# A change to a kernel

A Trainium2 kernel in Tile for eight cores. Each change is traced through the code before it is run; then its result is given, and at the end why.

## The inputs

From the reference program:

~~~python
kernel_name = 'mk_seq_postln_d1_jaxref_r8_1ee1c7'
~~~

The reference program's inputs, by name, type and shape, before any split over the cores:

~~~text
L0_attn_x: bfloat16 [16, 256, 128]
L0_attn_Wq: bfloat16 [128, 128]
L0_attn_Wk: bfloat16 [128, 128]
L0_attn_Wv: bfloat16 [128, 128]
L0_attn_Wo: bfloat16 [128, 128]
L0_attn_bo: bfloat16 [128]
L0_ffn_ln1_g: bfloat16 [128]
L0_ffn_ln1_b: bfloat16 [128]
L0_ffn_ln2_g: bfloat16 [128]
L0_ffn_ln2_b: bfloat16 [128]
L0_ffn_wq: bfloat16 [128, 128]
L0_ffn_bq: bfloat16 [128]
L0_ffn_wk: bfloat16 [128, 128]
L0_ffn_bk: bfloat16 [128]
L0_ffn_wv: bfloat16 [128, 128]
L0_ffn_bv: bfloat16 [128]
L0_ffn_wo: bfloat16 [128, 128]
L0_ffn_bo: bfloat16 [128]
L0_ffn_gate_w: bfloat16 [128, 8]
L0_ffn_gate_b: bfloat16 [8]
L0_ffn_w1: bfloat16 [8, 128, 512]
L0_ffn_b1: bfloat16 [8, 512]
L0_ffn_w2: bfloat16 [8, 512, 128]
L0_ffn_b2: bfloat16 [8, 128]
~~~

## The kernel

This version passes the check below.

~~~python
import contextlib
import numpy as np
from concourse import mybir
BF = mybir.dt.bfloat16
FH = mybir.dt.float16
F32 = mybir.dt.float32
ACTF = mybir.ActivationFunctionType
ALU = mybir.AluOpType
AX = mybir.AxisListType
P = 128
EPS = 1e-5
SCALE = 8.0 ** -0.5
SHIFT = -32.0
BIG = 1e30
def input_shard_spec():
    return {"L0_attn_x": (("core_a", "core_b", "hbm"), None, None)}
def kernel(tc, ins, outs):
    nc = tc.nc
    a = lambda n: ins["L0_attn_" + n]
    f = lambda n: ins["L0_ffn_" + n]
    out = outs[0]
    with contextlib.ExitStack() as st:
        const = st.enter_context(tc.sbuf_pool(name="const", bufs=1))
        work = st.enter_context(tc.sbuf_pool(name="work", bufs=2))
        ppool = st.enter_context(tc.sbuf_pool(name="ppool", bufs=12))
        midp = st.enter_context(tc.sbuf_pool(name="midp", bufs=4))
        psS = st.enter_context(tc.psum_pool(name="psS", bufs=3))
        psO = st.enter_context(tc.psum_pool(name="psO", bufs=2))
        psG = st.enter_context(tc.psum_pool(name="psG", bufs=3))
        ctab = np.zeros((P, 12), np.float32)
        for p in range(P):
            ctab[p, (p // 8) % 4] = 1.0
        ctab[:, 4:12] = 8.0 - np.arange(8)
        ctab_d = nc.inline_tensor(ctab)
        identb = const.tile([P, P], BF, name="identb")
        identh = const.tile([P, P], FH, name="identh")
        for t in (identb, identh):
            nc.gpsimd.memset(t[:], 0.0)
            nc.gpsimd.affine_select(
                out=t[:], in_=t[:], compare_op=ALU.not_equal, fill=1.0, base=0, pattern=[[-1, P]], channel_multiplier=1
            )
        MASK_PE = (0,1,2,3)
        maskneg = const.tile([P, P], BF, name="maskneg")
        nc.gpsimd.memset(maskneg[:], 0.0)
        nc.gpsimd.affine_select(
            out=maskneg[:],
            in_=maskneg[:],
            compare_op=ALU.is_ge,
            fill=-BIG,
            base=0,
            pattern=[[1, P]],
            channel_multiplier=-1,
        )
        wz = const.tile([P, 512], BF, name="wz")
        nc.vector.memset(wz[:].bitcast(F32), 0.0)
        KTq = []
        for b in range(2):
            t = const.tile([P, 4, 256], FH, name=f"KTq{b}")
            nc.vector.memset(t[:].rearrange("p j k -> p (j k)").bitcast(F32), 0.0)
            KTq.append(t)
        x_sb = const.tile([P, 4, P], BF, name="x_sb")
        xv = a("x").rearrange("b (c p) d -> p b c d", p=P)
        nc.sync.dma_start(out=x_sb[:, 0:2, :], in_=xv[:, 0])
        W = {}
        ct = const.tile([P, 12], F32, name="ct")
        for nm, eng in (("Wq", nc.sync), ("Wk", nc.scalar), (None, nc.sync), ("Wv", nc.scalar)):
            if nm is None:
                eng.dma_start(out=ct[:], in_=ctab_d[:, :])
                continue
            W[nm] = const.tile([P, P], BF, name="W_" + nm)
            eng.dma_start(out=W[nm][:], in_=a(nm)[:, :])
        hm, ew = ct[:, 0:4], ct[:, 4:12]
        nc.sync.dma_start(out=x_sb[:, 2:4, :], in_=xv[:, 1])
        W["Wo"] = const.tile([P, P], BF, name="W_Wo")
        nc.sync.dma_start(out=W["Wo"][:], in_=a("Wo")[:, :])
        def row_bc(src, n, name, eng):
            t = const.tile([P, n], BF, name=name)
            eng.dma_start(out=t[:], in_=src.rearrange("(o n) -> o n", o=1).broadcast_to([P, n]))
            return t
        bo_bc = row_bc(a("bo"), P, "bo_bc", nc.sync)
        col = {}
        def ld_col(nm):
            col[nm] = const.tile([P, 1], BF, name="c_" + nm)
            nc.sync.dma_start(out=col[nm][:], in_=f(nm).rearrange("(p o) -> p o", o=1))
        ld_col("ln1_g")
        ld_col("ln1_b")
        for nm in ("wk", "wq", "wv", "wo"):
            W[nm] = const.tile([P, P], BF, name="W_" + nm)
            nc.sync.dma_start(out=W[nm][:], in_=f(nm)[:, :])
            if nm == "wk":
                ld_col("bk")
            if nm == "wq":
                ld_col("bq")
        bv_bc = row_bc(f("bv"), P, "bv_bc", nc.sync)
        bof_bc = row_bc(f("bo"), P, "bof_bc", nc.sync)
        ld_col("ln2_g")
        ld_col("ln2_b")
        gb_bc = row_bc(f("gate_b"), 8, "gb_bc", nc.sync)
        gw = const.tile([P, 8], BF, name="gw")
        nc.sync.dma_start(out=gw[:], in_=f("gate_w")[:, :])
        w1 = const.tile([P, 8, 512], BF, name="w1")
        w2 = const.tile([P, 8, 4, P], BF, name="w2")
        b2 = const.tile([8, P], BF, name="b2")
        V = {}
        for L in range(2):
            for b in range(2):
                V[L, b] = const.tile([P, 2, 16, 9], FH, name=f"V{L}{b}")
                nc.gpsimd.memset(V[L, b][:, :, :, 8:9], 1.0)
        ones = const.tile([P, P], BF, name="ones")
        nc.gpsimd.memset(ones[:], 1.0 / P)
        mhalf = const.tile([P, 4], F32, name="mhalf")
        nc.gpsimd.memset(mhalf[:], -0.5)
        nc.sync.dma_start(out=b2[:], in_=f("b2")[:, :])
        b1r = const.tile([32, P], BF, name="b1r")
        nc.sync.dma_start(out=b1r[:], in_=f("b1").rearrange("e (c f) -> (e c) f", f=P))
        for q in range(4):
            nc.sync.dma_start(out=w1[:, 2 * q : 2 * q + 2], in_=f("w1")[2 * q : 2 * q + 2].rearrange("e h f -> h e f"))
            nc.sync.dma_start(
                out=w2[:, 2 * q : 2 * q + 2], in_=f("w2")[2 * q : 2 * q + 2].rearrange("e (c f) h -> f e c h", f=P)
            )
        ohp = []
        for u in range(4):
            t = const.tile([P, P], BF, name=f"ohp{u}")
            nc.gpsimd.memset(t[:], 0.0)
            ohp.append(t)
        def mm(o, l, r, start=True, stop=True):
            nc.tensor.matmul(o, l, r, start=start, stop=stop, skip_group_check=True)
        def transposed(src, ident, dt, n):
            ps = psG.tile([P, n, P], dt, name="tp", tag="G")
            for t in range(n):
                nc.tensor.transpose(ps[:, t, :], src[:, t, :], ident[:])
            return ps[:].rearrange("p t q -> p (t q)")
        quad = [slice(32 * j, 32 * j + 32) for j in range(4)]
        QK = {}
        def qkv0(b, hT):
            QT = work.tile([P, 256], FH, name="QT", tag="QT")
            QTm = work.tile([P, 4, 256], FH, name="QTm", tag="QTm")
            pq = psG.tile([P, 256], F32, name="q", tag="G")
            mm(pq[:], W["Wq"][:], hT[:])
            pk = psG.tile([P, 256], F32, name="k", tag="G")
            mm(pk[:], W["Wk"][:], hT[:])
            nc.vector.tensor_copy(QT[:], pq[:])
            if b == 0:
                for j in range(4):
                    nc.scalar.activation(KTq[b][quad[j], j], pk[quad[j]], ACTF.Copy)
                for i in range(4):
                    nc.vector.tensor_scalar(QTm[:, i], QT[:], hm[:, i : i + 1], None, ALU.mult)
            else:
                KT = work.tile([P, 256], FH, name="KT", tag="KT")
                nc.vector.tensor_copy(KT[:], pk[:])
                nc.vector.tensor_copy(KTq[b][quad[0], 0], KT[quad[0]])
                for i in range(4):
                    nc.vector.tensor_scalar(QTm[:, i], QT[:], hm[:, i : i + 1], None, ALU.mult)
                for j in range(1, 4):
                    nc.vector.tensor_copy(KTq[b][quad[j], j], KT[quad[j]])
            QK[0, b] = (QTm, KTq[b])
            yield
            pv = psG.tile([P, 2, P], F32, name="vps", tag="G")
            for t in range(2):
                mm(pv[:, t], hT[:, t * P : (t + 1) * P], W["Wv"][:])
            nc.vector.tensor_copy(V[0, b][:, :, :, 0:8], pv[:].rearrange("p t (h d) -> p t h d", d=8))
            yield
        def qkv1(b, t, hT):
            if t == 0:
                QK[1, b] = (work.tile([P, 4, 256], FH, name="QTm1", tag="QTm1"), KTq[b])
            QTm = QK[1, b][0]
            ts = slice(t * P, (t + 1) * P)
            pqk = psG.tile([P, 2, P], F32, name="qk", tag="G")
            mm(pqk[:, 1], W["wk"][:], hT[:, ts])
            mm(pqk[:, 0], W["wq"][:], hT[:, ts])
            KT = work.tile([P, P], FH, name="KT1", tag="KT1")
            nc.vector.tensor_scalar(KT[:], pqk[:, 1], col["bk"][:], None, ALU.add)
            QT = work.tile([P, P], FH, name="QT1", tag="QT1")
            nc.vector.tensor_scalar(QT[:], pqk[:, 0], col["bq"][:], None, ALU.add)
            nc.vector.tensor_copy(KTq[b][quad[0], 0, ts], KT[quad[0]])
            for j in range(1, 4):
                nc.gpsimd.tensor_copy(KTq[b][quad[j], j, ts], KT[quad[j]])
            for i in range(4):
                nc.vector.tensor_scalar(QTm[:, i, ts], QT[:], hm[:, i : i + 1], None, ALU.mult)
            yield
            pv = psG.tile([P, P], F32, name="vps", tag="G")
            mm(pv[:], ones[:], bv_bc[:], stop=False)
            mm(pv[:], hT[:, ts], W["wv"][:], start=False)
            o_ap = V[1, b][:, t, :, 0:8]
            src = pv[:].rearrange("p (h d) -> p h d", d=8)
            if b == 0:
                nc.scalar.activation(o_ap, src, ACTF.Copy)
            else:
                nc.vector.tensor_copy(o_ap, src)
            yield
        recs = const.tile([P, 8, 16], F32, name="recs")
        nrec = [0]
        def normalize(O, nq):
            n0 = nrec[0]
            nrec[0] = (n0 + nq) % 8
            rec = recs[:, n0 : n0 + nq]
            nc.vector.reciprocal(rec, O[:, :, :, 8])
            ctx = work.tile([P, nq, P], FH, name="ctx", tag="ctx")
            for t in range(nq):
                nc.vector.tensor_tensor(
                    ctx[:, t].rearrange("p (h d) -> p h d", d=8),
                    O[:, t, :, 0:8],
                    rec[:, t].unsqueeze(2).broadcast_to([P, 16, 8]),
                    ALU.mult,
                )
            return ctx
        def proj_out(ret, ctx, n, wo, res, bias):
            ps = psG.tile([P, n, P], F32, name="po", tag="G")
            for t in range(n):
                mm(ps[:, t], *res(t), start=(t == 0), stop=False)
                mm(ps[:, t], ones[:], bias[:], start=False, stop=False)
            ctxT = work.tile([P, n * P], FH, name="ctxT", tag="ctxT")
            nc.vector.tensor_copy(ctxT[:], transposed(ctx, identh, FH, n))
            yield
            for t in range(n):
                mm(ps[:, t], ctxT[:, t * P : (t + 1) * P], wo[:], start=False)
            ret.append(ps)
            yield
        def ln_stats(y, n):
            mv = work.tile([P, n, 2], F32, name="mv", tag="mv")
            for t in range(n):
                bn = work.tile([P, 6], F32, name="bn", tag="bn")
                nc.vector.bn_stats(bn[:], y[:, t])
                nc.vector.bn_aggr(mv[:, t], bn[:])
            return mv
        def exps(S, **kw):
            Pt = ppool.tile([P, 4, P], BF, name="Pt", tag="Pt")
            nc.scalar.activation(Pt[:].rearrange("p c q -> p (c q)"), S[:], ACTF.Exp, scale=SCALE, **kw)
            return Pt
        def causal(v, pat):
            nc.gpsimd.affine_select(
                out=v, in_=v, compare_op=ALU.is_ge, fill=0.0, base=0, pattern=pat + [[1, P]], channel_multiplier=-1
            )
        OO, PP = {}, {}
        def S_step(s, part=None):
            L, v = divmod(s, 8) if s < 8 else (1, s - 8)
            u, j = divmod(v, 4)
            b = u if L == 0 else u // 2
            qt = u % 2
            QTm, Kq = QK[L, b]
            tiles = PP.setdefault(s, {})
            if L == 0:
                src = [(kt, q) for kt, q in ((0, 0), (0, 1), (1, 1))]
            else:
                src = [(kt, qt) for kt in range(2)]
            for n, (kt, q) in enumerate(src):
                if part is not None and n != part:
                    continue
                S = psS.tile([P, 512], F32, name="S", tag="S")
                on_pe = L == 0 and kt == q and s in MASK_PE
                if on_pe:
                    mm(S[:], identb[:], maskneg[:].unsqueeze(1).broadcast_to([P, 4, P]), stop=False)
                mm(S[:], Kq[:, j, kt * P : (kt + 1) * P], QTm[:, :, q * P : (q + 1) * P], start=not on_pe)
                if L == 0:
                    Pt = exps(S)
                    if kt == q and not on_pe:
                        causal(Pt[:], [[0, 4]])
                else:
                    Pt = exps(S, bias=SHIFT)
                tiles[n] = Pt
        def warm(rhs=None):
            rhs = wz[:] if rhs is None else rhs
            t = psS.tile([P, 512], F32, name="warm", tag="S")
            n = rhs.shape[-1]
            mm(t[:, 0:n], rhs[:, 0:P], rhs)
        def PV_step(s, part=None):
            L, v = divmod(s, 8) if s < 8 else (1, s - 8)
            u, j = divmod(v, 4)
            b = u if L == 0 else u // 2
            Vt = V[L, b]
            T = PP[s]
            for t in range(2) if L == 0 else range(1):
                if part is not None and t != part:
                    continue
                key = (0, u, t) if L == 0 else (1, u)
                if j == 0:
                    OO[key] = psO.tile([P, 1, 16, 9], F32, name="O", tag="O")
                O = OO[key]
                for i in range(4):
                    h = 4 * j + i
                    if L == 0 and t == 0:
                        mm(O[:, 0, h], T[0][:, i], Vt[:, 0, h])
                    else:
                        lo, hi = (1, 2) if L == 0 else (0, 1)
                        mm(O[:, 0, h], T[lo][:, i], Vt[:, 0, h], stop=False)
                        mm(O[:, 0, h], T[hi][:, i], Vt[:, 1, h], start=False)
        live = {}
        x1s, lows = [None] * 2, {}
        def stage_a(b):
            xT = work.tile([P, 256], BF, name="xT", tag="xT")
            live["x"] = xT[:]
            nc.vector.tensor_copy(xT[:], transposed(x_sb[:, 2 * b : 2 * b + 2], identb, BF, 2))
            yield
            yield from qkv0(b, xT)
        def stage_c(b, t):
            ctx = normalize(OO[0, b, t], 1)
            ret = []
            yield from proj_out(ret, ctx, 1, W["Wo"], lambda _: (identb[:], x_sb[:, 2 * b + t]), bo_bc)
            ps = ret[0]
            if t == 0:
                lows[b] = (
                    work.tile([P, 2, 2], F32, name="mvc", tag="mvc"),
                    work.tile([P, 2], F32, name="q", tag="q"),
                    work.tile([P, 2], F32, name="r", tag="r"),
                    work.tile([P, 2, P], FH, name="xh", tag="xh"),
                    work.tile([P, 256], FH, name="hT", tag="hT"),
                )
            mv, q, r, xh, hT = lows[b]
            bn = work.tile([P, 6], F32, name="bn", tag="bn")
            nc.vector.bn_stats(bn[:], ps[:, 0])
            nc.vector.bn_aggr(mv[:, t], bn[:])
            nc.vector.tensor_scalar(q[:, t : t + 1], mv[:, t, 1:2], 1.0 + EPS, EPS * EPS, ALU.mult, ALU.add)
            nc.gpsimd.tensor_tensor(r[:, t : t + 1], q[:, t : t + 1], mhalf[:, 0:1], ALU.pow)
            nc.vector.tensor_scalar(xh[:, t], ps[:, 0], mv[:, t, 0:1], r[:, t : t + 1], ALU.subtract, ALU.mult)
            ts = slice(t * P, (t + 1) * P)
            nc.vector.tensor_scalar(
                hT[:, ts],
                transposed(xh[:, t : t + 1], identh, FH, 1),
                col["ln1_g"][:],
                col["ln1_b"][:],
                ALU.mult,
                ALU.add,
            )
            live["xh"], live["hT"] = xh[:, t], hT[:, ts]
            yield
            yield from qkv1(b, t, hT)
        def stage_c2(b):
            mv, q, r, xh, _ = lows[b]
            r0 = work.tile([P, 2], F32, name="r0", tag="r0")
            nc.vector.tensor_scalar(r0[:], mv[:, :, 1], EPS, None, ALU.add)
            nc.gpsimd.tensor_tensor(r0[:], r0[:], mhalf[:, 0:2], ALU.pow)
            nc.gpsimd.tensor_tensor(r[:], r[:], q[:], ALU.mult)
            nc.gpsimd.tensor_tensor(r0[:], r0[:], r[:], ALU.mult)
            x1 = const.tile([P, 2, P], FH, name=f"x1_{b}")
            for t in range(2):
                (nc.vector if b == 0 else nc.gpsimd).tensor_scalar(x1[:, t], xh[:, t], r0[:, t : t + 1], None, ALU.mult)
            x1s[b] = x1
        def rstd(mv):
            r = work.tile([P, 1], F32, name="r2", tag="r2")
            nc.vector.tensor_scalar(r[:], mv[:, 0, 1:2], EPS, None, ALU.add)
            nc.gpsimd.tensor_tensor(r[:], r[:], mhalf[:, 0:1], ALU.pow)
            return r
        G = {}
        def stage_e(u):
            b, qt = u // 2, u % 2
            ctx = normalize(OO[1, u], 1)
            ret = []
            yield from proj_out(ret, ctx, 1, W["wo"], lambda t: (identh[:], x1s[b][:, qt]), bof_bc)
            ps = ret[0]
            mv = ln_stats(ps, 1)
            r = rstd(mv)
            xh = work.tile([P, 1, P], FH, name="xh2", tag="xh2")
            nc.vector.tensor_scalar(xh[:, 0], ps[:, 0], mv[:, 0, 0:1], r[:], ALU.subtract, ALU.mult)
            x12 = const.tile([P, P], FH, name=f"x12{u}")
            nc.vector.tensor_tensor(x12[:], ps[:, 0], x1s[b][:, qt], ALU.add)
            hT = const.tile([P, P], FH, name=f"h2T{u}")
            nc.vector.tensor_scalar(
                hT[:], transposed(xh, identh, FH, 1), col["ln2_g"][:], col["ln2_b"][:], ALU.mult, ALU.add
            )
            ohT = const.tile([P, P], BF, name=f"ohT{u}")
            G[u] = (hT, ohp[u], ohT, x12)
            yield
            lg = psG.tile([P, 8], F32, name="lgp", tag="G")
            mm(lg[:], ones[:], gb_bc[:], stop=False)
            mm(lg[:], hT[:], gw[:], start=False)
            mx = work.tile([P, 1], F32, name="mx", tag="mx")
            nc.vector.tensor_reduce(out=mx[:], in_=lg[:], axis=AX.X, op=ALU.max)
            cand = work.tile([P, 8], F32, name="cand", tag="cand")
            nc.vector.scalar_tensor_tensor(cand[:], lg[:], mx[:], ew, ALU.is_ge, ALU.mult)
            mx2 = work.tile([P, 1], F32, name="mx2", tag="mx2")
            nc.vector.tensor_reduce(out=mx2[:], in_=cand[:], axis=AX.X, op=ALU.max)
            nc.vector.tensor_scalar(ohp[u][:, 0:8], cand[:], mx2[:], None, ALU.is_equal)
            yield
            nc.vector.tensor_copy(ohT[:], transposed(ohp[u][:].unsqueeze(1), identb, BF, 1))
            yield
        ON_DVE = {0: (0, 2, 4, 6), 1: (0, 3, 6), 2: (0, 3, 6), 3: (0, 3, 6)}
        b1T = const.tile([P, 8, 4], F32, name="b1T")
        nb1 = const.tile([P, 8, 4], BF, name="nb1")
        b1b = const.tile([P, 8, 4], BF, name="b1b")
        cst = {}
        cstT = {}
        for k in (0, 1):
            cst[k] = const.tile([P, P], FH, name=f"cst{k}")
            nc.gpsimd.memset(cst[k][:], 0.0)
            cstT[k] = const.tile([P, 8], FH, name=f"cstT{k}")
            nc.gpsimd.memset(cstT[k][:], 0.0)
        def b1_consts():
            ps = psG.tile([P, 32], BF, name="b1ps", tag="G")
            nc.tensor.transpose(ps[:], b1r[:], identb[0:32, 0:32])
            nc.vector.tensor_copy(b1T[:].rearrange("p e c -> p (e c)"), ps[:])
            nc.gpsimd.tensor_copy(b1b[:], b1T[:])
            nc.gpsimd.tensor_scalar(nb1[:], b1T[:], -1.0, None, ALU.mult)
        def moe_consts():
            pc = psG.tile([P, 8], F32, name="pc", tag="G")
            for e in range(8):
                for fc in range(4):
                    mm(pc[:, e : e + 1], w2[:, e, fc], b1b[:, e, fc : fc + 1], start=(e + fc == 0), stop=(fc == 3))
            nc.vector.tensor_copy(cstT[0][:, 0:7:2], pc[:, 0:7:2])
            nc.vector.tensor_copy(cstT[1][:, 0:7:3], pc[:, 0:7:3])
            yield
            for k in (0, 1):
                pt = psG.tile([8, P], FH, name="pt", tag="G")
                nc.tensor.transpose(pt[:], cstT[k][:], identh[:])
                nc.vector.tensor_tensor(cst[k][0:8], pt[:], b2[:], ALU.add)
            yield
        yms = {}
        mids, Ys = {}, {}
        def Z_step(k):
            u, e = divmod(k, 8)
            hT = G[u][0]
            z = psS.tile([P, 512], F32, name="z", tag="S")[:].rearrange("p (c t) -> p c t", c=4)
            for fc in range(4):
                mm(z[:, fc], w1[:, e, fc * P : (fc + 1) * P], hT[:], start=(fc == 0))
            mid = midp.tile([P, 4, P], BF, name="mid", tag="mid")
            if e in ON_DVE[u]:
                nc.vector.tensor_tensor(mid[:], z, nb1[:, e].unsqueeze(2).broadcast_to([P, 4, P]), ALU.max)
            else:
                for fc in range(4):
                    nc.scalar.activation(mid[:, fc], z[:, fc], ACTF.Relu, bias=b1T[:, e, fc : fc + 1])
            mids[k] = mid
        def D_step(k):
            u, e = divmod(k, 8)
            if e == 0:
                yms[u] = work.tile([P, 8, P], FH, name="ym", tag="ym")
            if e % 4 == 0:
                Ys[u] = psO.tile([P, 4, P], F32, name="Y", tag="O")
            Y, mid = Ys[u], mids.pop(k)
            for fc in range(4):
                mm(Y[:, e % 4], mid[:, fc], w2[:, e, fc], start=(e % 4 == 0 and fc == 0), stop=(fc == 3))
            if e % 4 == 3:
                g = e // 4
                oh = G[u][1]
                nc.vector.tensor_tensor(
                    yms[u][:, 4 * g : 4 * g + 4], Y[:], oh[:, 4 * g : 4 * g + 4].unsqueeze(2).broadcast_to([P, 4, P]), ALU.mult
                )
        def moe_out(u, hT, oh, ohT, x12, o):
            ym = yms[u]
            fin = psG.tile([P, P], F32, name="fin", tag="G")
            mm(fin[:], identh[:], x12[:], stop=False)
            mm(fin[:], ohT[:], cst[0 if u == 0 else 1][:], start=False, stop=False)
            for e in range(8):
                mm(fin[:], identh[:], ym[:, e], start=False, stop=(e == 7))
            mv = ln_stats(fin[:].unsqueeze(1), 1)
            r = rstd(mv)
            nc.vector.tensor_scalar(o, fin[:], mv[:, 0, 0:1], r[:], ALU.subtract, ALU.mult)
        o_tiles = []
        for u in range(4):
            o_tiles.append(const.tile([P, 1, P + 2 if u == 1 else P], BF, name=f"o_{u}"))
        okc = o_tiles[1][:, 0, P : P + 1]
        nc.gpsimd.memset(o_tiles[1][:, 0, P:], 1.0)
        def safe_check():
            clip = work.tile([P, P], F32, name="clip", tag="clip")
            rv = recs[:].rearrange("p t h -> p (t h)")
            nc.gpsimd.tensor_scalar(clip[:], rv, 1.0 / BIG, BIG, ALU.max, ALU.min)
            ok = work.tile([P, P], BF, name="ok", tag="ok")
            nc.vector.tensor_tensor(ok[:], clip[:], rv, ALU.is_equal)
            nc.vector.tensor_reduce(out=okc, in_=ok[:], axis=AX.X, op=ALU.min)
        gens = {"a0": stage_a(0), "a1": stage_a(1), **{f"c{b}{t}": stage_c(b, t) for b in range(2) for t in range(2)}}
        for u in range(4):
            gens[f"e{u}"] = stage_e(u)
        gens["mc"] = moe_consts()
        def run(prog):
            for tok in prog.split():
                if tok in gens:
                    next(gens[tok])
                elif tok[0] == "S":
                    n = tok[1:].rstrip("abc")
                    for part in tok[1 + len(n) :] or [None]:
                        S_step(int(n), part and "abc".index(part))
                elif tok[0] == "W":
                    n, _, k = tok[1:].partition(".")
                    for _ in range(int(n)):
                        warm(live[k] if k else None)
                elif tok[0] == "P":
                    n = tok[1:].rstrip("ab")
                    PV_step(int(n), "ab".index(tok[-1]) if len(n) < len(tok) - 1 else None)
                elif tok[0] == "Z":
                    Z_step(int(tok[1:]))
                elif tok[0] == "D":
                    D_step(int(tok[1:]))
                elif tok[0] == "f":
                    u = int(tok[1:])
                    moe_out(u, *G[u], o_tiles[u][:, 0, 0:P])
                elif tok == "x0" or tok == "x1":
                    stage_c2(int(tok[1]))
                elif tok == "ck":
                    safe_check()
                elif tok == "b1c":
                    b1_consts()
                elif tok == "c32":
                    for nm in ("bk", "bq"):
                        t = const.tile([P, 1], F32, name="c32_" + nm)
                        nc.gpsimd.tensor_copy(t[:], col[nm][:])
                        col[nm + "32"] = t
                else:
                    raise ValueError(tok)
        with tc.manual_schedule(engines={mybir.EngineType.PE}):
            run("W4 a0 a0 W2.x S0a S1a a0 a1 S2a P0a S3a P1a a1")
        run("c32 S0b S0c P2a S1b S1c P3a S2b P0b c00 S2c a1 S3b P1b S3c c00 P2b S4a S4b P3b c00 c01 S4c S5a c00 S5b c01 S5c c00 P4a S6a P4b c01")
        run("S6b P5a S6c P5b c01 S7a P6a S7b P6b c01 S7c S8a S9a P7a S10a P7b S11a")
        run("c10 S8b c10 S9b c11 P8 S10b c10 P9 S11b c11 c10 P10 c10 c11 P11 S12 c11 c11 b1c x0")
        run("S13 P12 S14 e0 e0 P13 x1 S15 P14 S16 P15 e0 e0 S17 P16 e1 e1 e0")
        run("S18 P17 Z0 S19 Z1 D0 P18 e1 e1 S20 Z2 D1 P19 e2 e2 e1 S21 Z3 D2 P20 mc mc S22 Z4 D3 P21")
        run("S23 Z5 D4 P22 e2 e2 P23 Z6 D5 e3 e3 e2 Z7 D6 Z8 D7 Z9 D8 Z10 D9 e3 e3 Z11 D10 Z12 D11 e3 Z13 D12")
        run("Z14 D13 Z15 D14 Z16 D15 f0 Z17 ck D16 Z18 D17 f1")
        run("Z19 D18 Z20 D19 Z21 D20 Z22 D21 Z23 D22 Z24 D23 Z25 D24 Z26 D25 f2")
        run("Z27 D26 Z28 D27 Z29 D28 Z30 D29 Z31 D30 D31 f3")
        def exact_attention(L, b):
            QTm, Kq = QK[L, b]
            Vt = V[L, b]
            Os = []
            for qt in range(2):
                O = psO.tile([P, 1, 16, 9], F32, name="Ox", tag="O")
                Os.append(O)
                for h in range(16):
                    j, i = divmod(h, 4)
                    S = psS.tile([P, 512], F32, name="S", tag="S")
                    mm(S[:, 0:256], QTm[:, i, qt * P : (qt + 1) * P], Kq[:, j, :])
                    sb = work.tile([P, 256], F32, name="sb", tag="sb")
                    nc.vector.tensor_copy(sb[:], S[:, 0:256])
                    if L == 0:
                        nc.gpsimd.affine_select(
                            out=sb[:],
                            in_=sb[:],
                            compare_op=ALU.is_ge,
                            fill=-BIG,
                            base=qt * P,
                            pattern=[[-1, 256]],
                            channel_multiplier=1,
                        )
                    m = work.tile([P, 1], F32, name="rm", tag="rm")
                    nc.vector.tensor_reduce(out=m[:], in_=sb[:], axis=AX.X, op=ALU.max)
                    nb = work.tile([P, 1], F32, name="nb", tag="nb")
                    nc.vector.tensor_scalar(nb[:], m[:], -SCALE, None, ALU.mult)
                    pe = work.tile([P, 2, P], BF, name="pe", tag="pe")
                    nc.scalar.activation(
                        pe[:].rearrange("p c k -> p (c k)"), sb[:], ACTF.Exp, scale=SCALE, bias=nb[:]
                    )
                    pT = work.tile([P, 256], BF, name="pT", tag="pT")
                    nc.vector.tensor_copy(pT[:], transposed(pe, identb, BF, 2))
                    o = O[:, 0, h]
                    mm(o, pT[:, 0:P], Vt[:, 0, h], stop=False)
                    mm(o, pT[:, P : 2 * P], Vt[:, 1, h], start=False)
            return Os
        ov = out.rearrange("(r b) (c p) d -> b c p r d", b=2, p=P)
        def gather(tiles, nm):
            ev = [const.tile([P, 8, t.shape[-1]], BF, name=f"{nm}{u}") for u, t in enumerate(tiles)]
            with tc.collective(replica_groups=[list(range(8))], shared_outs=[e[:] for e in ev], sems=4) as cc:
                for u in range(4):
                    cc.remote_dma_broadcast_einops(
                        ev[u][:], tiles[u][:, 0], remote_sem=cc.sems[u], repeat="R p f -> S p R f"
                    )
                for u in range(4):
                    cc.wait_inc(cc.sems[u], 16, acquire=[ev[u][:]])
            for u in range(4):
                nc.sync.dma_start(out=ov[u // 2, u % 2], in_=ev[u][:, :, 0:P])
            return ev
        ev = gather(o_tiles, "ev")
        pf = psG.tile([1, 8], F32, name="pf", tag="G")
        mm(pf[:], ones[:, 0:1], ev[1][:, :, P])
        mn = work.tile([1, 1], F32, name="mn", tag="mn")
        nc.vector.tensor_reduce(out=mn[:], in_=pf[:], axis=AX.X, op=ALU.min)
        flag = work.tile([1, 1], mybir.dt.int32, name="flag", tag="flag")
        nc.vector.tensor_scalar(flag[:], mn[:], 1.0, None, ALU.not_equal)
        unsafe = nc.values_load(flag[:], min_val=0, max_val=1)
        with tc.If(unsafe > 0, preferred_fallthrough_block=False):
            xo = [const.tile([P, 1, P], BF, name=f"xo_{u}") for u in range(4)]
            for b in range(2):
                for _ in stage_a(b):
                    pass
                Os = exact_attention(0, b)
                for t in range(2):
                    OO[0, b, t] = Os[t]
                    for _ in stage_c(b, t):
                        pass
                stage_c2(b)
                Os = exact_attention(1, b)
                for qt in range(2):
                    OO[1, 2 * b + qt] = Os[qt]
                    for _ in stage_e(2 * b + qt):
                        pass
            for u in range(4):
                for k in range(8 * u, 8 * u + 8):
                    Z_step(k)
                    D_step(k)
                moe_out(u, *G[u], xo[u][:, 0])
            gather(xo, "xev")
~~~

## The check

Each version is built for the chip and then run in the instruction-level simulator with its race detector on. The run must end, and the outputs must be finite and agree with the reference within bounds. A version can fail by a data race, a semaphore race, a deadlock, NaN or inf, wrong values, a read of memory that it has not written, or a refusal by the build. The simulator fills memory that was never written with NaN and refuses most reads of bytes that still belong to an earlier tile. Tile gives a tile its slot at its first write; tiles of one tag take their slots in the order in which the code first writes them, while other ready work may be reordered; a deadlock over slots is found when the kernel is built.

## Change 1, to the kernel above

~~~diff
--- before.py
+++ after.py
@@ -497,11 +497,10 @@
         with tc.manual_schedule(engines={mybir.EngineType.PE}):
             run("W4 a0 a0 W2.x S0a S1a a0 a1 S2a P0a S3a P1a a1")
         run("c32 S0b S0c P2a S1b S1c P3a S2b P0b c00 S2c a1 S3b P1b S3c c00 P2b S4a S4b P3b c00 c01 S4c S5a c00 S5b c01 S5c c00 P4a S6a P4b c01")
-        run("S6b P5a S6c P5b c01 S7a P6a S7b P6b c01 S7c S8a S9a P7a S10a P7b S11a")
-        run("c10 S8b c10 S9b c11 P8 S10b c10 P9 S11b c11 c10 P10 c10 c11 P11 S12 c11 c11 b1c x0")
-        run("S13 P12 S14 e0 e0 P13 x1 S15 P14 S16 P15 e0 e0 S17 P16 e1 e1 e0")
-        run("S18 P17 Z0 S19 Z1 D0 P18 e1 e1 S20 Z2 D1 P19 e2 e2 e1 S21 Z3 D2 P20 mc mc S22 Z4 D3 P21")
-        run("S23 Z5 D4 P22 e2 e2 P23 Z6 D5 e3 e3 e2 Z7 D6 Z8 D7 Z9 D8 Z10 D9 e3 e3 Z11 D10 Z12 D11 e3 Z13 D12")
+        run("S6b P5a S6c P5b c01 S7a P6a S7b P6b c01 S7c S8a P7a S9a P7b c10 S10a c11 S11a")
+        run("c10 S8b c11 S9b c10 P8 S10b c11 P9 c10 S11b c11 P10 c10 x0 S12 c11 P11 e0 S13 e0 P12 b1c S14 P13 e0 S15 P14 x1 e0 S16 P15 e0")
+        run("S17 e1 P16 e1 e1 Z0 S18 e1 P17 e1 Z1 D0 S19")
+        run("P18 Z2 D1 S20 Z3 D2 P19 e2 S21 e2 Z4 D3 P20 S22 Z5 D4 mc mc P21 S23 e2 e2 Z6 D5 P22 e2 Z7 D6 P23 Z8 D7 e3 e3 Z9 D8 e3 e3 Z10 D9 e3 Z11 D10 Z12 D11 Z13 D12")
         run("Z14 D13 Z15 D14 Z16 D15 f0 Z17 ck D16 Z18 D17 f1")
         run("Z19 D18 Z20 D19 Z21 D20 Z22 D21 Z23 D22 Z24 D23 Z25 D24 Z26 D25 f2")
         run("Z27 D26 Z28 D27 Z29 D28 Z30 D29 Z31 D30 D31 f3")
~~~

### Trace

1. The diff has one hunk. It replaces five `run(...)` strings with four and alters only the order of the tokens S8a to Z13/D12. The first three `run` strings before "S7c" and the last three are kept. Nothing is resized. Tags whose order of first writes may move are `G` (psG, 3), `O` (psO, 2), `S` (psS, 3), `Pt` (12), `mid` (4) and the work tags (2).

2. Are all tokens still present, once each?
 - S: S8a–S11a and S8b–S11b, then S12–S16, S17–S19 and S20–S23.
 - P: P7a, P7b, P8–P15, P16, P17, P18–P23.
 - Z0–Z13 and D0–D12 are there, and the next string begins with "Z14 D13".
 - b1c, x0, x1 and two mc are there. The token multiset is complete.

3. Does any generator run out, since `next` would raise? `stage_c` yields 2 (proj_out) + 1 + 2 (qkv1) = 5. c01 gets three in the kept string and two here. c10 gets 1 + 4 and c11 gets 1 + 4. `stage_e` yields 2 + 3 = 5: e0 has five in the second new string, e1 five in the third, e2 2 + 2 + 1, e3 2 + 2 + 1. `moe_consts` yields twice. All counts end at exactly five or two.

4. Are names defined before use?
 - c10(1) reads `OO[0, 1, 0]`, complete at P7a; c11(1) reads `OO[0, 1, 1]`, complete at P7b. Both come after P7b.
 - S8b needs key tile 1 from c01(4), and P8 needs `V[1, 0]` from c00(5) and c01(5), both earlier.
 - S16 needs `QK[1, 1]` and `KTq[1]` from c10(4) and c11(4), which precede S12 and P11. P16 needs both fifth steps, also earlier.
 - e0(1) stands after P11 and after x0, so `x1s[0]` exists for the `res` lambda. e1(1) follows P15; e2(1) follows P19 and x1; e3(1) follows P23.
 - x1 follows c11(3), so `lows[1]` is full.
 - Z0 follows e0(3) and b1c, which fill `G[0]`, `b1T` and `nb1`. Z8 follows e1(3), D3 follows e0(4), and mc follows b1c.
 Each reader has its writer ahead in code order, so Tile records a true read-after-write.

5. `KTq[1]` is overwritten by c10(4), after S7c, the last layer 0 reader. `KTq[0]` is not rewritten in the moved region.

6. psO, two slots: does a first write find one? P8 takes the slot freed by c10's `normalize`; P12 takes c11's. P16 takes O(1,0)'s, freed at e0(1). D0's Y takes O(1,1)'s, freed at e1(1). P20 follows both e2(1), which frees O(1,2), and D3, which frees Y. D4 takes the other of those two slots. D8 follows D7 and e3(1). At most two tiles are live, so code order itself is feasible.

7. psG, three slots: could held `po` tiles fill it? c10(1) has po and tp, and tp is freed by the `ctxT` copy. c11(1) adds a second po and a tp: three live, which fits. c10(3) takes one tp and frees its po at the `xh` write; c11(3) does likewise. Only then comes c10(4)'s `qk`. During b1c only e0's po is held; during mc only e2's po plus one of pc or pt. No third po is ever open.

8. `Pt`: four are live at the start of the first new string; "S6b" makes 5, and the peak is 6 after S9b, below 12. `mid` has at most two live, because D trails Z by one. `S` tiles are freed by their exp, relu or max.

9. Work tags: `ctxT` holds c10's and c11's together, two slots, both read in step 2 before e0(1) needs one. `mvc`, `q`, `r`, `xh` and `hT` hold `lows[0]` and `lows[1]`, exactly two. `QTm1` likewise. `ym[2]` at D16 still follows f0.

10. Does `recs` lose a row? `normalize` calls run c00, c01, c10, c11, e0, e1, e2, e3, so rows 0–7 are each filled once before `ck`.

11. Accumulation bits: po stays open between steps 1 and 2, but has its own bank. The Trainium skill's PSUM page limits what `first_mm` clears to the written bank and quadrants, so a neighbour's start does not touch it. Per-head groups in O remain adjacent matmuls.

12. No fault is found. The riskiest place is c10 and c11 in lockstep over psG, closed by c10(3) preceding c11(3) and by `ctxT` copying out each tp at once. P20 and D4 on psO close through e2(1) and D3. The forecast is that the reordered version passes.

Verdict before the run: it passes the check (chance of passing: 90 in 100).

### Result

The version passed the check.

## Why change 1 passed

A near version read memory that it had not written, or went out of bounds:

~~~text
concourse.bass_interp.WorkerFailure: Worker process crashed during simulation: 1 (exit code 1), 2 (exit code 1), 3 (exit code 1), 4 (exit code 1), 5 (exit code 1), 6 (exit code 1), 7 (exit code 1), 8 (exit code 1)
Worker 1 raised RuntimeError: Attempt to read data for psum tensor O_897 (id: 93) accessed memory that's potentially conflicting with
- O_656 (line 277, id: 64)
(The other workers' errors are in this exception's `raised`, and on stderr.)
~~~

From that version to this one:

~~~diff
--- before.py
+++ after.py
@@ -501,5 +501,5 @@
         run("c10 S8b c11 S9b c10 P8 S10b c11 P9 c10 S11b c11 P10 c10 x0 S12 c11 P11 e0 S13 e0 P12 b1c S14 P13 e0 S15 P14 x1 e0 S16 P15 e0")
         run("S17 e1 P16 e1 e1 Z0 S18 e1 P17 e1 Z1 D0 S19")
-        run("P18 Z2 D1 S20 Z3 D2 e2 P19 S21 e2 Z4 D3 P20 S22 Z5 D4 mc mc P21 S23 e2 e2 Z6 D5 P22 e2 Z7 D6 P23 Z8 D7 e3 e3 Z9 D8 e3 e3 Z10 D9 e3 Z11 D10 Z12 D11 Z13 D12")
+        run("P18 Z2 D1 S20 Z3 D2 P19 e2 S21 e2 Z4 D3 P20 S22 Z5 D4 mc mc P21 S23 e2 e2 Z6 D5 P22 e2 Z7 D6 P23 Z8 D7 e3 e3 Z9 D8 e3 e3 Z10 D9 e3 Z11 D10 Z12 D11 Z13 D12")
         run("Z14 D13 Z15 D14 Z16 D15 f0 Z17 ck D16 Z18 D17 f1")
         run("Z19 D18 Z20 D19 Z21 D20 Z22 D21 Z23 D22 Z24 D23 Z25 D24 Z26 D25 f2")
~~~

The order that the near version broke lies between PV steps and `stage_e`. `PV_step(s)` for one layer 1 unit writes only heads `h = 4 * j + i`, four per step, into `OO[(1, u)]`. Unit 2 is P16, P17, P18 and P19, so heads 12 to 15 arrive only with P19. The first `next` of e2 runs `normalize(OO[1, u], 1)`, which reads all 16 heads: `O[:, :, :, 8]` and `O[:, t, :, 0:8]`.

This version has "D2 P19 e2", so in code order every read follows its write and Tile can order the two. The near version has "D2 e2 P19". Its read is traced before the write of heads 12 to 15, so no read-after-write dependency on P19 can exist. Those bytes of the slot still belonged to the previous `O` tile; the message names `O_897` as read and `O_656` as the conflicting owner. Likely `O_897` is unit 2 and `O_656` unit 0, whose slot psO with `bufs=2` reuses.

The rule comes from the code and the message: Tile orders dependent accesses to a tile by code order, so a tile must be filled by lines that precede its reader. Units 0, 1 and 3 pass the same test: e0 follows P11, e1 follows P15, e3 follows P23.

On a chip. No chip run of this version is shown, and a pass in the simulator leaves that open.

The trace in hindsight. The forecast was right. Step 4 decided it: "e2(1) follows P19 and x1" is the order whose loss broke the near version, though the step does not spell out that P19 supplies heads 12 to 15. Step 12 named psG under c10 and c11 as riskiest; the near run failed on psO instead. One loose count in step 1: "The first three `run` strings before "S7c" and the last three are kept"; two leading strings are kept whole and the third is replaced, with its beginning through "S7c S8a" unchanged. Recounted and holding: five generator steps for c10, c11 and e0 to e3, a `Pt` peak of 6, two live psO tiles, three live psG tiles. The pass settles the slot-order doubts of steps 6 and 7 for the build.

To carry over. When tokens of a hand-written schedule move, list for each consumer which partial steps fill its tile, and check that the last of them stands before the consumer in the code, since Tile derives its ordering from that order.
